# A change to a kernel

A Trainium2 kernel in Tile for eight cores. Each change is traced through the code before it is run; then its result is given, and at the end why.

## The inputs

From the reference program:

~~~python
kernel_name = 'mk_seq_postln_d1_jaxref_r8_4b2c8f'
~~~

The reference program's inputs, by name, type and shape, before any split over the cores:

~~~text
L0_attn_hidden: bfloat16 [4, 1024, 128]
L0_attn_norm1_w: bfloat16 [128]
L0_attn_norm2_w: bfloat16 [128]
L0_attn_g_wq: bfloat16 [128, 128]
L0_attn_g_kv_down: bfloat16 [128, 32]
L0_attn_g_k_up: bfloat16 [32, 32]
L0_attn_g_v_up: bfloat16 [32, 32]
L0_attn_g_wo: bfloat16 [128, 128]
L0_attn_l_wq: bfloat16 [128, 128]
L0_attn_l_wk: bfloat16 [128, 32]
L0_attn_l_wv: bfloat16 [128, 32]
L0_attn_l_wo: bfloat16 [128, 128]
L0_ffn_sg_w: bfloat16 [256, 128]
L0_ffn_su_w: bfloat16 [256, 128]
L0_ffn_sd_w: bfloat16 [128, 256]
L0_ffn_router_w: bfloat16 [8, 128]
L0_ffn_routing_bias: bfloat16 [8]
L0_ffn_wg: bfloat16 [8, 256, 128]
L0_ffn_wu: bfloat16 [8, 256, 128]
L0_ffn_wd: bfloat16 [8, 128, 256]
~~~

## The kernel

This version passes the check below. Parts that the changes do not touch are left out, as marked.

~~~python
import numpy as np
import ml_dtypes
from concourse import mybir
import concourse.bass as bass
from concourse.replica_groups import get_hbm_peer
from concourse.libnrt import (
    PhysicalAddress,
    get_dma_mask_from_physical,
    logical_to_physical_core_id,
)
F32 = mybir.dt.float32
BF = mybir.dt.bfloat16
FH = mybir.dt.float16
I32 = mybir.dt.int32
A = mybir.ActivationFunctionType
Op = mybir.AluOpType
AX = mybir.AxisListType
Pool = mybir.EngineType.Pool
S, D, HD, NG, NKV = 1024, 128, 8, 4, 4
E_N, I_N = 8, 256
QK_EPS = 1e-6
LN_EPS = 1e-5
SCALE = 1.0 / np.sqrt(8.0).astype(np.float32)
SMAX = float(8.0 * SCALE)
NEG = -30000.0
MREF = -8.0
SAFE = 1.01
def input_shard_spec():
    return {"L0_attn_hidden": (("core_a", "core_b"), None, None)}
def _consts():
    r = np.arange(128)
# ... lines 32 to 37 left out
    b["tri"] = np.tile(np.where(np.arange(64)[None, :] >= k64[:, None], 0.0, NEG), (1, 2))
    b["epsm"] = np.full((128, 128), 1e-6 / 128)
    b["onec"] = np.full((128, 1), 1.0 / 128)
    perm = np.zeros((128, 128))
    perm[kv * 32 + g * 8 + d, r] = 1.0
# ... lines 43 to 46 left out
    h = {}
    h["gmask"] = np.repeat((g[:, None] == np.arange(4)[None, :]).astype(float), 128, axis=1)
    h["lv"] = (r[:, None] // 32 == (c32 // 8)[None, :]).astype(float)
    f = {}
    f["blk8"] = (r[:, None] // 8 == r[None, :] // 8) / 8.0
    f["idf"] = np.eye(128)
    def rope(base, t, dd):
        inv = 1.0 / base ** (np.arange(0, 8, 2, dtype=np.float32) / np.float32(8))
        ang = t.astype(np.float32) * inv.astype(np.float32)[dd // 2][:, None]
        return np.cos(ang), np.sin(ang) * np.where(dd % 2 == 0, -1.0, 1.0)[:, None]
# ... lines 57 to 67 left out
    dq = qi[:, None] - tloc[None, :]
# ... lines 69 to 95 left out
        for g_ in range(4):
# ... lines 97 to 107 left out
    return b, h, f, fq, hb_b, hb_h, hb_f, hb_e
def _pack(cols, dt):
    off, parts, o = {}, [], 0
    for k, v in cols.items():
        off[k] = (o, v.shape[1])
        o += v.shape[1]
        parts.append(np.asarray(v, np.float32))
    return off, np.concatenate(parts, 1).astype(dt)
def kernel(tc, ins, outs):
    nc = tc.nc
    V, ACT, PE, GP = nc.vector, nc.scalar, nc.tensor, nc.gpsimd
# ... lines 119 to 148 left out
    ):
        wtile = cst.tile([128, 512], BF, name="wtile")
        V.memset(wtile[:], 0.0)
        od0 = pod.tile([128, 512], F32, name="od", tag="od")
        for _ in range(8):
            PE.matmul(od0[:], wtile[:, 0:128], wtile[:], start=True, stop=True)
        def load(eng, shape, dt, src, name):
            t = cst.tile(shape, dt, name=name)
            eng.dma_start(out=t[:], in_=src)
            return t
        ACT.preload_act_table_set("natural_log_exp_and_others")
        bias = cst.tile([128, 8], F32, name="bias")
        for i, v in enumerate((QK_EPS, LN_EPS, -SMAX, 1e-12, 0.0, 1.0, 1e-12, QK_EPS)):
            V.memset(bias[:, i : i + 1], v)
        b_qk, b_ln, b_mx, b_e2, b_0, b_1 = (bias[:, i : i + 1] for i in range(6))
        xt = big.tile([128, 8, 128], BF, name="xt")
        xv = x_d.rearrange("o (t p) d -> p (o t) d", p=128)
        sb = cst.tile(list(bblob.shape), BF, name="sb")
# ... lines 167 to 169 left out
        kvu = cst.tile([32, 64], BF, name="kvu")
# ... lines 171 to 177 left out
        sq_c = cst.tile([128, 2048], F32, name="sq_c")
# ... lines 179 to 186 left out
        wog = load(nc.sync, [128, 128], BF, ins["L0_attn_g_wo"][:, :], "wog")
        lwq = load(nc.sync, [128, 128], BF, ins["L0_attn_l_wq"][:, :], "lwq")
        lwkv = cst.tile([128, 64], BF, name="lwkv")
# ... lines 190 to 192 left out
        xo = big.tile([128, 4, 128], BF, name="xo")
        xs = x_d.rearrange("o (u b p) d -> (o b) p u d", b=2, p=128)
        nc.sync.dma_start(out=xo[:], in_=xs[bass.ds(hb, 1)].rearrange("o p u d -> (o p) u d"))
        xh = big.tile([32, 4, 128], BF, name="xh")
# ... lines 197 to 206 left out
        lmx = [cst.tile([128, 4, 512], BF, name=f"lmx{i}") for i in range(2)]
# ... lines 208 to 218 left out
        wgn = big.tile([128, 18, 128], BF, name="wgn")
        wun = big.tile([128, 18, 128], BF, name="wun")
        wdn = big.tile([128, 9, 256], BF, name="wdn")
# ... lines 222 to 226 left out
        nc.sync.dma_start(out=wdn[:, 0:8, :], in_=ins["L0_ffn_wd"].rearrange("e h i -> h e i"))
        def mk(tile, off):
            def get(name):
                o, n = off[name]
                return tile[:, o : o + n]
            return get
        B, H, F, Q = mk(sb, boff), mk(sh, hoff), mk(sf, foff), mk(sq_c, qoff)
        TB, TH, TF, TE = mk(stb, tbs), mk(sth, tho), mk(stf, tfo), mk(ste, teo)
# ... lines 235 to 237 left out
        bz = cst.tile([128, 1], F32, name="bz")
        neghalf = cst.tile([128, 2], F32, name="neghalf")
        V.memset(neghalf[:], -0.5)
        rbuf = [big.tile([128, 2, 160], BF, name=f"rbuf{u}") for u in range(4)]
        gat = [big.tile([128, 8, n, 128], BF, name=f"gat{i}") for i, n in enumerate((2, 2))]
        x2n = big.tile([128, 4, 128], F32, name="x2n")
        x2T = big.tile([128, 512], BF, name="x2T")
        wgT = big.tile([128, 18, 128], BF, name="wgT")
        wuT = big.tile([128, 18, 128], BF, name="wuT")
        wdT = big.tile([128, 18, 128], BF, name="wdT")
        wrot = [0]
        def wps(shape, dt=F32, t=None):
            if t is None:
                wrot[0] ^= 1
                t = wrot[0]
            return pwk.tile(shape, dt, name=f"w{t}", tag=f"w{t}")
        w1 = cst.tile([128, 1], F32, name="w1")
# ... lines 255 to 257 left out
        kvdT = cst.tile([32, 128], BF, name="kvdT")
        V.tensor_copy(kvdT[:], pk[:])
        pkv = wps([128, 64])
        PE.matmul(pkv[:], kvdT[:], kvu[:], start=True, stop=True)
        xT = big.tile([128, 1024], BF, name="xT")
        sqx = big.tile([128, 1024], BF, name="sqx")
        for h in range(2):
            pT = wps([128, 512], BF)
            for t in range(4):
                PE.transpose(pT[:, t * 128 : (t + 1) * 128], xt[:, h * 4 + t, :], ident)
            sl = slice(h * 512, (h + 1) * 512)
            if h == 0:
                V.tensor_copy(xT[:, sl], pT[:])
            else:
                ACT.copy(xT[:, sl], pT[:])
            V.tensor_tensor(sqx[:, sl], xT[:, sl], xT[:, sl], op=Op.mult)
        def swap(eng, t):
            a = t[:, 0, :].rearrange("p (a b) -> p a b", b=2)
            b = t[:, 1, :].rearrange("p (a b) -> p a b", b=2)
            eng.tensor_copy(b[:, :, 0:1], a[:, :, 1:2])
            eng.tensor_copy(b[:, :, 1:2], a[:, :, 0:1])
        def split(t, shape, nm):
            hi = cst.tile(shape, BF, name=nm + "h")
            lo = cst.tile(shape, BF, name=nm + "l")
            V.tensor_copy(hi[:], t[:])
            V.tensor_tensor(lo[:], t[:], hi[:], op=Op.subtract)
            return hi, lo
        kf = cst.tile([128, 3, 32], F32, name="kf")
        V.tensor_scalar(kf[:, 0, :], pkv[:, 0:32], w1[:], None, op0=Op.mult)
        V.tensor_scalar(kf[:, 2, :], pkv[:, 32:64], w1[:], None, op0=Op.mult)
        swap(V, kf)
        kfs = split(kf, [128, 3, 32], "kf")
        def perm_swap(wsrc, wsc, nm):
            t = cst.tile([128, 2, 128], F32, name=nm)
            V.tensor_scalar(
                t[:, 0, :].rearrange("p (g k d) -> p k g d", g=4, k=4),
                wsrc[:].rearrange("p (k g d) -> p k g d", k=4, g=4),
                wsc[:], None, op0=Op.mult,
            )
            swap(V, t)
            return t
        qf = perm_swap(wq, w1, "qf")
        qfs = split(qf, [128, 2, 128], "qf")
        nrm = cst.tile([128, 9], F32, name="nrm")
        onef = cst.tile([128, 1], F32, name="onef")
        V.memset(onef[:], 1.0)
        def norm2(ms, rs, shape, i):
            r2 = wk.tile(shape, F32, name="r2", tag="r2_%d" % (shape[-1] * len(shape)))
            GP.tensor_tensor(r2[:], rs[:], rs[:], op=Op.mult)
            V.tensor_tensor_reduce(
                r2[:], ms[:], r2[:], 1.0, 0.0, Op.mult, Op.max, nrm[:, i : i + 1]
            )
        def guard(i0, n, body):
            ind = wo.tile([128, n], F32, name=f"ind{i0}")
            V.tensor_scalar(ind[:], nrm[:, i0 : i0 + n], SAFE, None, op0=Op.is_gt)
            cnt = pls.tile([1, n], F32, name="lsp", tag="lsp")
            PE.matmul(cnt[:], onef[:], ind[:], start=True, stop=True)
            ci = wo.tile([1, 1], I32, name=f"ci{i0}")
            V.tensor_reduce(ci[:], cnt[:], axis=AX.X, op=Op.max)
            bad = nc.values_load(
                ci[0:1, 0:1], engines=(mybir.EngineType.PE, mybir.EngineType.DVE), min_val=0, max_val=128
            )
            with tc.If(bad > 0):
                body()
        def true_max(u):
            for a in range(2):
                T = 256 * u + 128 * a + 128
                mx = wo.tile([128, 8, 2], F32, name="gmx", tag="gmx")
                V.memset(mx[:], NEG)
                for g_ in range(4):
                    for l in range(2):
                        for c in range(0, T, 512):
                            w = min(512, T - c)
                            sp = wps([128, 512])
                            last = c + w == T
                            PE.matmul(
                                sp[:, 0:w].rearrange("p (j k) -> p j k", k=64), qgs[u][:, g_, 128 * a : 128 * a + 128],
                                kbd[:, c // 64 : (c + w) // 64, l, :], start=True, stop=not last,
                            )
                            if last:
                                PE.matmul(sp[:, w - 128 : w], ident, B("triq"), start=False, stop=True)
                            V.tensor_reduce(mx[:, 2 * g_ + l, c // 512 : c // 512 + 1], sp[:, 0:w], axis=AX.X, op=Op.max)
                neg = wo.tile([128, 8], F32, name="gneg", tag="gneg")
                V.tensor_reduce(neg[:], mx[:], axis=AX.X, op=Op.max)
                V.tensor_scalar(neg[:], neg[:], -1.0, None, op0=Op.mult)
                nT = wps([8, 128])
                PE.transpose(nT[:], neg[:], idf)
                nS = wo.tile([8, 128], F32, name="gnS", tag="gnS")
                V.tensor_copy(nS[:], nT[:])
                dl = wps([128, 128])
                PE.matmul(dl[:], TE("augsel")[0:8, :], nS[:], start=True, stop=True)
                for g_ in range(4):
                    rows = slice(32 * g_, 32 * g_ + 32)
                    q = qgs[u][rows, g_, 128 * a : 128 * a + 128]
                    V.tensor_tensor(q, q, dl[rows, :], op=Op.add)
        kps = wps([128, 2, 256])
        n = 0
        for i in range(2):
            for k in range(2):
                for c in range(4):
                    PE.matmul(
                        kps[32 * c : 32 * c + 32, k, :], kfs[i][:, k, :], xT[:, 256 * c : 256 * c + 256],
                        start=(i == 0 and k == 0), stop=(i == 1 and k == 1), tile_position=(0, 32 * c),
                    )
        ksq = wo.tile([128, 256], F32, name="ksq")
        ACT.activation(ksq[:], kps[:, 0, :], A.Square)
        kms = wps([128, 256])
        PE.matmul(kms[:], F("blk8"), ksq[:], start=True, stop=False)
        for c in range(4):
            PE.matmul(
                kms[32 * c : 32 * c + 32, :], B("epsm")[:, 0:32], sqx[:, 256 * c : 256 * c + 256],
                start=False, stop=True, tile_position=(0, 32 * c),
            )
        krs = wo.tile([128, 256], F32, name="krs")
        ACT.activation(krs[:], kms[:], A.Ln, bias=b_e2)
        ACT.activation(krs[:], krs[:], A.Exp, scale=-0.5)
        k1 = wo.tile([128, 256], F32, name="k1")
        k2 = wo.tile([128, 256], F32, name="k2")
        norm2(kms, krs, [128, 256], 0)
        V.tensor_tensor(k1[:], kps[:, 0, :], F("cosk"), op=Op.mult)
        V.tensor_tensor(k2[:], kps[:, 1, :], F("sink"), op=Op.mult)
        V.tensor_tensor(k1[:], k1[:], k2[:], op=Op.add)
        khat = big.tile([128, 256], FH, name="khat")
        V.tensor_tensor(khat[:], k1[:], krs[:], op=Op.mult)
        kbd = big.tile([128, 16, 2, 64], FH, name="kbd")
        def kspread(c, eng):
            p = wps([128, 2, 256])
            for kl in range(2):
                r = slice(32 * c, 32 * c + 32)
                PE.matmul(
                    p[:, kl, :], TH(f"sel{kl}")[r, :], khat[r, :], start=(kl == 0), stop=(kl == 1), tile_position=(32 * c, 0)
                )
            o = kbd[:, 4 * c : 4 * c + 4, :, :].rearrange("p j l k -> p l j k")
            i = p[:].rearrange("p l (j k) -> p l j k", k=64)
            V.tensor_tensor(o, i, TE("kaug")[:, :, None, None].to_broadcast([128, 2, 4, 64]), op=Op.add)
        qgs = [big.tile([128, 4, 256], FH, name=f"qg{u}") for u in range(4)]
        def qchain(u):
            sl = slice(u * 256, (u + 1) * 256)
            pq = wps([128, 2, 256])
            for k in range(2):
                for i in range(2):
                    PE.matmul(
                        pq[:, k, :], qfs[i][:, k, :], xT[:, sl], start=(i == 0 and k == 0), stop=(i == 1 and k == 1)
                    )
            sq = wk.tile([128, 256], F32, name="sq")
            ACT.activation(sq[:], pq[:, 0, :], A.Square)
            ms = wps([128, 256])
            PE.matmul(ms[:], F("blk8"), sq[:], start=True, stop=False)
            PE.matmul(ms[:], B("epsm"), sqx[:, sl], start=False, stop=True)
            rs = wk.tile([128, 256], F32, name="rs")
            ACT.activation(rs[:], ms[:], A.Ln, bias=b_e2)
            ACT.activation(rs[:], rs[:], A.Exp, scale=-0.5)
            t1 = wk.tile([128, 256], F32, name="t1")
            t2 = wk.tile([128, 256], F32, name="t2")
            V.tensor_tensor(t1[:], pq[:, 0, :], Q(f"cosq{u}"), op=Op.mult)
            V.tensor_tensor(t2[:], pq[:, 1, :], Q(f"sinq{u}"), op=Op.mult)
            V.tensor_tensor(t1[:], t1[:], t2[:], op=Op.add)
            qh = wk.tile([128, 256], FH, name="qh")
            V.tensor_tensor(qh[:], t1[:], rs[:], op=Op.mult)
            V.tensor_scalar(qh[:], qh[:], TE("qm"), TE("qa"), op0=Op.mult, op1=Op.add)
            norm2(ms, rs, [128, 256], 1 + u)
            V.tensor_tensor(
                qgs[u][:].rearrange("p g (a t) -> p g a t", a=2),
                qh[:].rearrange("p (a t) -> p a t", a=2)[:, None, :, :].to_broadcast([128, 4, 2, 128]),
                H("gmask").rearrange("p (g t) -> p g t", g=4)[:, :, None, :].to_broadcast([128, 4, 2, 128]),
                op=Op.mult,
            )
        vbd = big.tile([128, 16, 32], FH, name="vbd")
        def vchain():
            rp = wps([128, 16])
            for kl in range(2):
                for j in range(16):
                    PE.matmul(
                        rp[64 * kl : 64 * kl + 64, j : j + 1], sqx[:, 64 * j : 64 * j + 64], B("onec"),
                        start=(j == 0), stop=(j == 15), tile_position=(0, 64 * kl),
                    )
            rv = wo.tile([128, 16], F32, name="rv")
            ACT.activation(rv[:], rp[:], A.Ln, bias=b_qk)
            ACT.activation(rv[:], rv[:], A.Exp, scale=-0.5)
            pv = wps([128, 16, 32])
            for kl in range(2):
                for j in range(16):
                    for i in range(2):
                        PE.matmul(
                            pv[64 * kl : 64 * kl + 64, j, :], xT[:, 64 * j : 64 * j + 64], kfs[i][:, 2, :],
                            start=(j == 0 and i == 0), stop=(j == 15 and i == 1), tile_position=(0, 64 * kl),
                        )
            vt = wo.tile([128, 16, 32], F32, name="vt")
            V.tensor_tensor(vt[:], pv[:], rv[:, :, None].to_broadcast([128, 16, 32]), op=Op.mult)
            V.tensor_tensor(vt[:], vt[:], TH("vmask")[:, None, :].to_broadcast([128, 16, 32]), op=Op.mult)
            V.tensor_tensor(vbd[:], vt[:], TH("vones")[:, None, :].to_broadcast([128, 16, 32]), op=Op.add)
        qchain(0)
        kspread(0, V)
        guard(0, 2, lambda: true_max(0))
        vchain()
        for _ in range(8):
            PE.matmul(od0[:], wtile[:, 0:128], wtile[:], start=True, stop=True)
        for g_ in gat:
            GP.memset(g_[:].rearrange("p a b c -> p (a b c)").bitcast(F32), 0.0)
        with tc.collective(
            replica_groups=[list(range(8))], shared_outs=[b[:] for b in rbuf] + [g_[:] for g_ in gat], sems=6
        ) as cc:
            oTu = [big.tile([128, 2, 2, 160], BF, name=f"oTu{u}") for u in range(4)]
            V.memset(oTu[0][:, 0, :, 0:32], 0.0)
            aend, lend = {}, {}
            zt = {u0: big.tile([128, 2, 8], F32, name=f"zt{u0}") for u0 in (0, 2)}
            def attention(u):
                od = pod.tile([128, 256], F32, name="od", tag="od")
                nk = 4 * u + 4
                for j in range(nk):
                    yield
                    lo = max(0, 64 * (j - 4 * u))
                    n = 256 - lo
                    diag = j >= 4 * u
                    sp = psc.tile([128, 2, 512], F32, name="scps", tag="scps")
                    for b in range(2):
                        o = sp[:, b, 0 : 2 * n].rearrange("p (g t) -> p g t", g=2)
                        PE.matmul(o, kbd[:, j, :, :], qgs[u][:, 2 * b : 2 * b + 2, lo:256], start=True, stop=not diag)
                        if diag:
                            PE.matmul(
                                o[:, :, 0:64], ident, B("tri").rearrange("p (g t) -> p g t", g=2), start=False, stop=True
                            )
                    p = ptp.tile([128, 2, 512], FH, name="p", tag="p")
                    aend[u] = ACT.activation(p[:, :, 0 : 2 * n], sp[:, :, 0 : 2 * n], A.Exp, scale=float(SCALE))
                    for g in range(4):
                        PE.matmul(
                            od[32 * g : 32 * g + 32, lo:256], vbd[:, j, :], p[:, g // 2, (g % 2) * n : (g % 2) * n + n],
                            start=(j == 0), stop=(j == nk - 1), tile_position=(0, 32 * g),
                        )
                rc = wk.tile([128, 256], F32, name="rc")
                nm = wk.tile([128, 256], F32, name="nm")
                V.stream_shuffle(rc[:], od[:], [i ^ 16 for i in range(32)])
                V.tensor_scalar(nm[:], od[:], own[:, 0:1], None, op0=Op.mult)
                V.tensor_scalar(rc[:], rc[:], own[:, 0:1], own[:, 1:2], op0=Op.mult, op1=Op.add)
                if u == 3:
                    V.reciprocal(rc[:], rc[:])
                else:
                    ACT.activation(rc[:], rc[:], A.Ln, bias=b_0)
                    ACT.activation(rc[:], rc[:], A.Exp, scale=-1.0)
                of = wk.tile([128, 256], F32, name="of")
                V.tensor_tensor(of[:], nm[:], rc[:], op=Op.mult)
                of2 = of[:].rearrange("p (h t) -> p h t", h=2)
                V.tensor_copy(oTu[u][:, :, 0, 32:160], of2)
                V.tensor_tensor(oTu[u][:, :, 1, 32:160], of2, oTu[u][:, :, 0, 32:160], op=Op.subtract)
                GP.tensor_copy(oTu[u][:, 1, :, 0:32], oTu[u][:, 0, :, 128:160])
                if u > 0:
                    GP.tensor_copy(oTu[u][:, 0, :, 0:32], oTu[u - 1][:, 1, :, 128:160])
                for arm in tc.SwitchCoreId([Pool], n=128):
                    peer = get_hbm_peer(arm.pa)
                    ph = 1 - (arm.logical % 2)
                    cc.remote_dma(
                        rbuf[u][:], oTu[u][:, ph, :, :], remote_sem=cc.sems[u],
                        pid=peer.peer_pid, routing_id=peer.peer_routing_id, dma_engine_mask=peer.peer_dma_mask,
                    )
                cc.wait_inc(cc.sems[u], 16, acquire=[rbuf[u][:]])
            def local(u0, nu, gate=None):
                nb = 5 * nu
                def wl(shape, dt=F32, t=None):
                    return wps(shape, dt, t)
                def wt(shape, dt, nm):
                    return (wk, wo)[nu - 1].tile(shape, dt, name=nm, tag=f"{nm}_{nu}")
                def tab(nm, w):
                    return TF(nm)[:, u0 * w : (u0 + nu) * w]
                om = wk.tile([128, 2, nu, 160], BF, name="om", tag=f"om{nu}")
# ... lines 522 to 534 left out
                sx1 = wt([128, nu, 160], BF, "sx1")
                V.tensor_copy(x1h[:], x1[:])
                ACT.activation(sx1[:], x1[:], A.Square)
                V.tensor_tensor(x1l[:], x1[:], x1h[:], op=Op.subtract)
                qk = []
                for nm, w_, t0, w in (("k", lks, 0, 160), ("q", lqs, 32, 128)):
                    pa, pb = wl([128, nu, w]), wl([128, nu, w])
                    for k, q in ((0, pa), (1, pb)):
                        for m, (wi, xx) in enumerate(((0, x1h), (1, x1h), (0, x1l))):
                            PE.matmul(q[:], w_[wi][:, k, :], xx[:, :, t0:160], start=(m == 0), stop=(m == 2))
                    sq2 = wt([128, nu, w], F32, "sq2" + nm)
                    a1 = wt([128, nu, w], F32, "a1" + nm)
                    a2 = wt([128, nu, w], F32, "a2" + nm)
                    ACT.activation(sq2[:], pa[:], A.Square)
                    V.tensor_tensor(a1[:], pa[:], tab("cosl" + nm, w).rearrange("p (v t) -> p v t", v=nu), op=Op.mult)
                    V.tensor_tensor(a2[:], pb[:], tab("sinl" + nm, w).rearrange("p (v t) -> p v t", v=nu), op=Op.mult)
                    ms2 = pls.tile([128, nu, w], F32, name="lsp", tag="lsp")
                    PE.matmul(ms2[:], F("blk8"), sq2[:], start=True, stop=False)
                    PE.matmul(ms2[:], B("epsm"), sx1[:, :, t0:160], start=False, stop=True)
                    rs2 = wt([128, nu, w], F32, "rs2" + nm)
                    ACT.activation(rs2[:], ms2[:], A.Ln, bias=b_e2)
                    ACT.activation(rs2[:], rs2[:], A.Exp, scale=-0.5)
                    V.tensor_tensor(a1[:], a1[:], a2[:], op=Op.add)
                    norm2(ms2, rs2, [128, nu, w], 5 + u0 + len(qk))
                    o = wt([128, nu, w], FH, "lq" + nm)
                    V.tensor_tensor(o[:], a1[:], rs2[:], op=Op.mult)
                    qk.append(o)
                kk, qq = qk
                lkb = wt([128, nb, 4, 32], FH, "lkb")
                km = H("kmask4").rearrange("p (v k) -> p v k", v=4)
                V.tensor_tensor(
                    lkb[:],
                    kk[:].rearrange("p v (b k) -> p (v b) k", k=32)[:, :, None, :].to_broadcast([128, nb, 4, 32]),
                    km[:, None, :, :].to_broadcast([128, nb, 4, 32]),
                    op=Op.mult,
                )
                qg = wt([128, 4, nu, 128], FH, "qg")
                V.tensor_tensor(
                    qg[:], qq[:, None, :, :].to_broadcast([128, 4, nu, 128]),
                    H("gmask").rearrange("p (g t) -> p g t", g=4)[:, :, None, :].to_broadcast([128, 4, nu, 128]), op=Op.mult,
                )
                def true_lmax():
                    for v in range(nu):
                        qm = TB("qmask0") if u0 + v == 0 else TB("qmask")
                        mx = wo.tile([128, 16, 2], F32, name="lmx_", tag="lmx_")
                        for g_ in range(4):
                            for h, (b0, b1) in enumerate(((0, 3), (3, 5))):
                                w = 128 * (b1 - b0)
                                sp = wps([128, 512])
                                PE.matmul(
                                    sp[:, 0:w], qg[:, g_, v, :],
                                    lkb[:, 5 * v + b0 : 5 * v + b1, :, :].rearrange("p b v k -> p (b v k)"),
                                    start=True, stop=False,
                                )
                                PE.matmul(sp[:, 0:w], ident, qm[:, 128 * b0 : 128 * b1], start=False, stop=True)
                                V.tensor_reduce(
                                    mx[:, 4 * g_ : 4 * g_ + 4, h],
                                    sp[:, 0:w].rearrange("p (b v k) -> p v b k", v=4, k=32), axis=AX.XY, op=Op.max,
                                )
                        neg = wo.tile([128, 16], F32, name="lneg", tag="lneg")
                        V.tensor_reduce(neg[:], mx[:], axis=AX.X, op=Op.max)
                        V.tensor_scalar(neg[:], neg[:], -1.0, None, op0=Op.mult)
                        nT = wps([16, 128])
                        PE.transpose(nT[:], neg[:], idf)
                        nS = wo.tile([16, 128], F32, name="lnS", tag="lnS")
                        V.tensor_copy(nS[:], nT[:])
                        for hh in range(2):
                            rt = wo.tile([16, 512], F32, name="lrt", tag="lrt")
                            t0 = 64 * hh
                            for co, n, qs in ((0, 32, t0), (128, 64, t0), (384, 32, t0 + 32)):
                                V.tensor_tensor(
                                    rt[:, co : co + 4 * n].rearrange("p (g t) -> p g t", g=4),
                                    nS[:, None, qs : qs + n].to_broadcast([16, 4, n]),
                                    F("g16")[0:16, :, None].to_broadcast([16, 4, n]), op=Op.mult,
                                )
                            mp = wps([128, 512])
                            PE.matmul(mp[:], F("l16")[0:16, :], rt[:], start=True, stop=True)
                            o = lmx[u0 // 2][:, 2 * v + hh, :]
                            V.tensor_tensor(o, o, mp[:], op=Op.add)
                guard(5 + u0, 2, true_lmax)
                pr_ = wl([128, nb, 33])
                for kv_ in range(4):
                    for kb in range(nb):
                        c0 = 32 * (kb % 5)
                        for m, (xx, wi) in enumerate(((x1h, 0), (x1h, 1), (x1l, 0))):
                            PE.matmul(
                                pr_[32 * kv_ : 32 * kv_ + 32, kb, 0:32], xx[:, kb // 5, c0 : c0 + 32], lvs[wi][:],
                                start=(kb == 0 and m == 0), stop=False, tile_position=(0, 32 * kv_),
                            )
                        PE.matmul(
                            pr_[32 * kv_ : 32 * kv_ + 32, kb, 32:33], sx1[:, kb // 5, c0 : c0 + 32], B("onec"),
                            start=False, stop=(kb == nb - 1), tile_position=(0, 32 * kv_),
                        )
                rl = wt([128, nb], F32, "rl")
                ACT.activation(rl[:], pr_[:, :, 32], A.Ln, bias=b_qk)
                ACT.activation(rl[:], rl[:], A.Exp, scale=-0.5)
                lvt = wt([128, nb, 32], F32, "lvt")
                V.tensor_tensor(lvt[:], pr_[:, :, 0:32], rl[:, :, None].to_broadcast([128, nb, 32]), op=Op.mult)
                lvb = wt([128, nb, 32], FH, "lvb")
                V.tensor_tensor(lvb[:], lvt[:], H("lv")[:, None, :].to_broadcast([128, nb, 32]), op=Op.mult)
                lod = wl([128, 2, 128 * nu])
                tl_ = wrot[0]
                def pvs(v, hh, p, regs):
                    for m, (kb, co, n, qs) in enumerate((regs[1], regs[0], regs[2])):
                        for g in range(4):
                            g2 = (g + 2) % 4
                            rhs = p[:, co + g * n : co + g * n + n]
                            fl = dict(
                                start=(v == 0 and hh == 0 and m == 0 and g < 2),
                                stop=(v == nu - 1 and hh == 1 and m == 2 and g >= 2),
                            )
                            q0 = 128 * v + qs
                            PE.matmul(
                                lod[32 * g : 32 * g + 32, 0, q0 : q0 + n], lvb[:, kb, :], rhs,
                                tile_position=(0, 32 * g), **fl,
                            )
                            PE.matmul(
                                lod[32 * g2 : 32 * g2 + 32, 1, q0 : q0 + n], H("lv"), rhs,
                                tile_position=(0, 32 * g2), **fl,
                            )
                def scores(v, hh, sp):
                    PE.matmul(sp, ident, lmx[u0 // 2][:, 2 * v + hh, :], start=True, stop=False)
                    k0, t0 = 5 * v + 2 * hh, 64 * hh
                    regs = [(k0, 0, 32, t0), (k0 + 1, 128, 64, t0), (k0 + 2, 384, 32, t0 + 32)]
                    for m, (kb, co, n, qs) in enumerate(regs):
                        PE.matmul(
                            sp[:, co : co + 4 * n].rearrange("p (g t) -> p g t", g=4), lkb[:, kb, :, :],
                            qg[:, :, v, qs : qs + n], start=False, stop=(m == 2),
                        )
                    return regs
                if u0 == 0:
                    for v in range(nu):
                        for hh in range(2):
                            sp = pls.tile([128, 512], F32, name="lsp", tag="lsp") if hh == 0 else wl([128, 512], F32, 1 - tl_)
                            regs = scores(v, hh, sp[:])
                            p = ptp.tile([128, 512], FH, name="lp", tag="lp")
                            ACT.activation(p[:], sp[:], A.Exp, scale=float(SCALE))
                            pvs(v, hh, p, regs)
                else:
                    for v in range(nu):
                        sp = psc.tile([128, 2, 512], F32, name="scps", tag="scps")
                        rg = [scores(v, hh, sp[:, hh, :]) for hh in range(2)]
                        p = ptp.tile([128, 2, 512], FH, name="p", tag="p")
# ... lines 678 to 743 left out
            def wtrans(njobs):
                for _ in range(njobs):
                    if not wjobs:
                        return
                    dst, si, ks = wjobs.pop(0)
                    pt_ = pls.tile([128, 512], BF, name="lsp", tag="lsp")
                    for m, k in enumerate(ks):
                        src = (wgn[:, k, :], wun[:, k, :], wdn[:, k // 2, (k % 2) * 128 : (k % 2) * 128 + 128])[si]
                        PE.transpose(pt_[:, m * 128 : (m + 1) * 128], src, ident)
                    V.tensor_copy(
                        dst[:, ks[0] : ks[0] + len(ks), :].rearrange("p a b -> p (a b)"), pt_[:, 0 : 128 * len(ks)]
                    )
            def run(gen, n=None):
                k = 0
                for _ in gen:
                    k += 1
                    if n is not None and k > n:
                        return
            run(attention(0))
            qchain(1)
            kspread(1, V)
            guard(2, 1, lambda: true_max(1))
            w2 = cst.tile([128, 1], F32, name="w2")
            V.tensor_copy(w2[:], w2b[:])
            lqs = split(perm_swap(lwq, w2, "lqf"), [128, 2, 128], "lqs")
            lkf = cst.tile([128, 2, 128], F32, name="lkf")
            for g in range(4):
                V.tensor_scalar(lkf[:, 0, 32 * g : 32 * g + 32], lwkv[:, 0:32], w2[:], None, op0=Op.mult)
            swap(GP, lkf)
            lks = split(lkf, [128, 2, 128], "lks")
            lvf = cst.tile([128, 32], F32, name="lvf")
            V.tensor_scalar(lvf[:], lwkv[:, 32:64], w2[:], None, op0=Op.mult)
            lvs = split(lvf, [128, 32], "lvs")
            wop = []
            for nm, w in (("wogp", wog), ("wolp", wol)):
                pp = wps([128, 128])
                PE.matmul(pp[:], B("perm"), w[:], start=True, stop=True)
                t = cst.tile([128, 128], BF, name=nm)
                V.tensor_copy(t[:], pp[:])
                wop.append(t)
            wogp, wolp = wop
            rwf = cst.tile([128, 8], F32, name="rwf")
            V.tensor_copy(rwf[:], rwb[:])
            rbias = cst.tile([128, 8], F32, name="rbias")
            V.tensor_copy(rbias[:], rbias_b[:])
            wtrans(3)
            run(attention(1))
            qchain(2)
            kspread(2, V)
            qchain(3)
            kspread(3, V)
            guard(3, 2, lambda: (true_max(2), true_max(3)))
            wtrans(4)
            a2 = attention(2)
            run(a2, 3)
            local(0, 2)
            wtrans(4)
            run(a2)
            a3 = attention(3)
            wtrans(4)
            run(a3)
            groups = ((0, 2), (2, 2))
            outb = [big.tile([128, nu, 128], BF, name=f"outb{i}") for i, (u0, nu) in enumerate(groups)]
            def moe(gi, silu, banks):
                u0, nu = groups[gi]
                n_ = 128 * nu
                ts = slice(128 * u0, 128 * u0 + n_)
                zf = wk.tile([128, nu, 128], F32, name="zf", tag=f"zf{nu}")
                for n, e in enumerate([8] + list(range(8))):
                    bk = banks[n % len(banks)]
                    if bk == "w":
                        gt, ut = wps([128, 2, n_], F32, 0)[:], wps([128, 2, n_], F32, 1)[:]
                    else:
                        gu = psc.tile([128, 2, 2, 256], F32, name="scps", tag="scps")
# ... lines 818 to 822 left out
                    sl_ = wk.tile([128, 2, n_], BF, name="sl_", tag=f"sl{nu}")
                    h_ = wk.tile([128, 2, n_], BF, name="h_", tag=f"h{nu}")
                    if silu:
                        last = ACT.activation(sl_[:], gt, A.Silu)
                    else:
                        sg = wk.tile([128, 2, n_], F32, name="sg", tag=f"sg{nu}")
# ... lines 829 to 833 left out
                    yp = (pod, pls)[n % 2].tile(
# ... lines 835 to 849 left out
                st4 = wk.tile([128, nu, 6], F32, name="st4", tag=f"st4{nu}")
                mv4 = wk.tile([128, nu, 2], F32, name="mv4", tag=f"mv4{nu}")
# ... lines 852 to 854 left out
                r4 = wk.tile([128, nu], F32, name="r4", tag=f"r4{nu}")
# ... lines 856 to 861 left out
                for arm in tc.SwitchCoreId([Pool], n=128):
# ... lines 863 to 871 left out
                    else:
# ... lines 873 to 876 left out
                        cc.wait_inc(cc.sems[4 + gi], tot, acquire=[gat[gi][:]])
                return last
            with tc.issue_after(aend[3].ins):
                t1_ = ACT.preload_act_table_set("silu_and_others")
            with tc.issue_after(t1_.ins):
                la = moe(0, True, "ss")
            with tc.issue_after(la.ins):
                t2_ = ACT.preload_act_table_set("natural_log_exp_and_others")
            with tc.issue_after(t2_.ins):
                local(2, 2)
            with tc.issue_after(lend[0].ins):
                t3_ = ACT.preload_act_table_set("silu_and_others")
            with tc.issue_after(t3_.ins):
                moe(1, True, "ssw")
        for gi, (u0, nu) in enumerate(groups):
            ov = out_d.rearrange("b (u h p) d -> h p b u d", u=4, h=2)[:, :, :, u0 : u0 + nu, :]
            nc.sync.dma_start(out=ov[0][:, 0, :, :], in_=outb[gi][:])
            for b in range(4):
                for h in range(2):
                    if b == 0 and h == 0:
                        continue
                    eng = (nc.sync, nc.scalar)[(2 * b + h) % 2]
                    eng.dma_start(out=ov[h][:, b, :, :], in_=gat[gi][:, 2 * b + h, :, :])
~~~

## The check

Each version is built for the chip and then run in the instruction-level simulator with its race detector on. The run must end, and the outputs must be finite and agree with the reference within bounds. A version can fail by a data race, a semaphore race, a deadlock, NaN or inf, wrong values, a read of memory that it has not written, or a refusal by the build. The simulator fills memory that was never written with NaN and refuses most reads of bytes that still belong to an earlier tile. Tile gives a tile its slot at its first write; tiles of one tag take their slots in the order in which the code first writes them, while other ready work may be reordered; a deadlock over slots is found when the kernel is built.

## Change 1, to the kernel above

~~~diff
--- before.py
+++ after.py
@@ -24,7 +24,7 @@
 SMAX = float(8.0 * SCALE)
 NEG = -30000.0
 MREF = -8.0
-SAFE = 1.01
+LIM = 1.0e3
 def input_shard_spec():
     return {"L0_attn_hidden": (("core_a", "core_b"), None, None)}
 def _consts():
@@ -259,6 +259,7 @@
         V.tensor_copy(kvdT[:], pk[:])
         pkv = wps([128, 64])
         PE.matmul(pkv[:], kvdT[:], kvu[:], start=True, stop=True)
+        chk = cst.tile([128, 8], F32, name="chk")
         xT = big.tile([128, 1024], BF, name="xT")
         sqx = big.tile([128, 1024], BF, name="sqx")
         for h in range(2):
@@ -270,7 +271,9 @@
                 V.tensor_copy(xT[:, sl], pT[:])
             else:
                 ACT.copy(xT[:, sl], pT[:])
-            V.tensor_tensor(sqx[:, sl], xT[:, sl], xT[:, sl], op=Op.mult)
+            V.tensor_tensor_reduce(
+                sqx[:, sl], xT[:, sl], xT[:, sl], 1.0, 0.0, Op.mult, Op.max, chk[:, h : h + 1]
+            )
         def swap(eng, t):
             a = t[:, 0, :].rearrange("p (a b) -> p a b", b=2)
             b = t[:, 1, :].rearrange("p (a b) -> p a b", b=2)
@@ -298,27 +301,23 @@
             return t
         qf = perm_swap(wq, w1, "qf")
         qfs = split(qf, [128, 2, 128], "qf")
-        nrm = cst.tile([128, 9], F32, name="nrm")
         onef = cst.tile([128, 1], F32, name="onef")
         V.memset(onef[:], 1.0)
-        def norm2(ms, rs, shape, i):
-            r2 = wk.tile(shape, F32, name="r2", tag="r2_%d" % (shape[-1] * len(shape)))
-            GP.tensor_tensor(r2[:], rs[:], rs[:], op=Op.mult)
-            V.tensor_tensor_reduce(
-                r2[:], ms[:], r2[:], 1.0, 0.0, Op.mult, Op.max, nrm[:, i : i + 1]
-            )
-        def guard(i0, n, body):
+        def absmax(i, t):
+            V.tensor_reduce(chk[:, i : i + 1], t, axis=AX.X, op=Op.max, apply_absolute_value=True)
+        def flag(i0, n, engines):
             ind = wo.tile([128, n], F32, name=f"ind{i0}")
-            V.tensor_scalar(ind[:], nrm[:, i0 : i0 + n], SAFE, None, op0=Op.is_gt)
+            V.tensor_scalar(ind[:], chk[:, i0 : i0 + n], LIM, None, op0=Op.is_gt)
             cnt = pls.tile([1, n], F32, name="lsp", tag="lsp")
             PE.matmul(cnt[:], onef[:], ind[:], start=True, stop=True)
             ci = wo.tile([1, 1], I32, name=f"ci{i0}")
             V.tensor_reduce(ci[:], cnt[:], axis=AX.X, op=Op.max)
-            bad = nc.values_load(
-                ci[0:1, 0:1], engines=(mybir.EngineType.PE, mybir.EngineType.DVE), min_val=0, max_val=128
-            )
-            with tc.If(bad > 0):
-                body()
+            return nc.values_load(ci[0:1, 0:1], engines=engines, min_val=0, max_val=128)
+        E_ = mybir.EngineType
+        V.tensor_scalar(chk[:, 0:2], chk[:, 0:2], 1.0 / LIM, None, op0=Op.mult)
+        absmax(2, qf[:].rearrange("p a b -> p (a b)"))
+        absmax(3, kf[:].rearrange("p a b -> p (a b)"))
+        bad = flag(0, 4, (E_.PE, E_.DVE, E_.Activation))
         def true_max(u):
             for a in range(2):
                 T = 256 * u + 128 * a + 128
@@ -346,10 +345,8 @@
                 V.tensor_copy(nS[:], nT[:])
                 dl = wps([128, 128])
                 PE.matmul(dl[:], TE("augsel")[0:8, :], nS[:], start=True, stop=True)
-                for g_ in range(4):
-                    rows = slice(32 * g_, 32 * g_ + 32)
-                    q = qgs[u][rows, g_, 128 * a : 128 * a + 128]
-                    V.tensor_tensor(q, q, dl[rows, :], op=Op.add)
+                q = dq[:, u, 128 * a : 128 * a + 128]
+                V.tensor_tensor(q, q, dl[:], op=Op.add)
         kps = wps([128, 2, 256])
         n = 0
         for i in range(2):
@@ -373,7 +370,6 @@
         ACT.activation(krs[:], krs[:], A.Exp, scale=-0.5)
         k1 = wo.tile([128, 256], F32, name="k1")
         k2 = wo.tile([128, 256], F32, name="k2")
-        norm2(kms, krs, [128, 256], 0)
         V.tensor_tensor(k1[:], kps[:, 0, :], F("cosk"), op=Op.mult)
         V.tensor_tensor(k2[:], kps[:, 1, :], F("sink"), op=Op.mult)
         V.tensor_tensor(k1[:], k1[:], k2[:], op=Op.add)
@@ -390,6 +386,8 @@
             o = kbd[:, 4 * c : 4 * c + 4, :, :].rearrange("p j l k -> p l j k")
             i = p[:].rearrange("p l (j k) -> p l j k", k=64)
             V.tensor_tensor(o, i, TE("kaug")[:, :, None, None].to_broadcast([128, 2, 4, 64]), op=Op.add)
+        dq = big.tile([128, 4, 256], FH, name="dq")
+        GP.tensor_copy(dq[:].rearrange("p u t -> p (u t)"), TE("qa").to_broadcast([128, 1024]))
         qgs = [big.tile([128, 4, 256], FH, name=f"qg{u}") for u in range(4)]
         def qchain(u):
             sl = slice(u * 256, (u + 1) * 256)
@@ -414,8 +412,9 @@
             V.tensor_tensor(t1[:], t1[:], t2[:], op=Op.add)
             qh = wk.tile([128, 256], FH, name="qh")
             V.tensor_tensor(qh[:], t1[:], rs[:], op=Op.mult)
-            V.tensor_scalar(qh[:], qh[:], TE("qm"), TE("qa"), op0=Op.mult, op1=Op.add)
-            norm2(ms, rs, [128, 256], 1 + u)
+            return qh
+        def qspread(u, qh):
+            V.scalar_tensor_tensor(qh[:], qh[:], TE("qm"), dq[:, u, :], op0=Op.mult, op1=Op.add)
             V.tensor_tensor(
                 qgs[u][:].rearrange("p g (a t) -> p g a t", a=2),
                 qh[:].rearrange("p (a t) -> p a t", a=2)[:, None, :, :].to_broadcast([128, 4, 2, 128]),
@@ -446,10 +445,15 @@
             V.tensor_tensor(vt[:], pv[:], rv[:, :, None].to_broadcast([128, 16, 32]), op=Op.mult)
             V.tensor_tensor(vt[:], vt[:], TH("vmask")[:, None, :].to_broadcast([128, 16, 32]), op=Op.mult)
             V.tensor_tensor(vbd[:], vt[:], TH("vones")[:, None, :].to_broadcast([128, 16, 32]), op=Op.add)
-        qchain(0)
+        q0 = qchain(0)
+        vchain()
+        with tc.If(bad > 0):
+            for u in range(4):
+                kspread(u, V)
+                qspread(u, qchain(u))
+                true_max(u)
+        qspread(0, q0)
         kspread(0, V)
-        guard(0, 2, lambda: true_max(0))
-        vchain()
         for _ in range(8):
             PE.matmul(od0[:], wtile[:, 0:128], wtile[:], start=True, stop=True)
         for g_ in gat:
@@ -555,7 +559,6 @@
                     ACT.activation(rs2[:], ms2[:], A.Ln, bias=b_e2)
                     ACT.activation(rs2[:], rs2[:], A.Exp, scale=-0.5)
                     V.tensor_tensor(a1[:], a1[:], a2[:], op=Op.add)
-                    norm2(ms2, rs2, [128, nu, w], 5 + u0 + len(qk))
                     o = wt([128, nu, w], FH, "lq" + nm)
                     V.tensor_tensor(o[:], a1[:], rs2[:], op=Op.mult)
                     qk.append(o)
@@ -573,6 +576,26 @@
                     qg[:], qq[:, None, :, :].to_broadcast([128, 4, nu, 128]),
                     H("gmask").rearrange("p (g t) -> p g t", g=4)[:, :, None, :].to_broadcast([128, 4, nu, 128]), op=Op.mult,
                 )
+                pr_ = wl([128, nb, 33])
+                for kv_ in range(4):
+                    for kb in range(nb):
+                        c0 = 32 * (kb % 5)
+                        for m, (xx, wi) in enumerate(((x1h, 0), (x1h, 1), (x1l, 0))):
+                            PE.matmul(
+                                pr_[32 * kv_ : 32 * kv_ + 32, kb, 0:32], xx[:, kb // 5, c0 : c0 + 32], lvs[wi][:],
+                                start=(kb == 0 and m == 0), stop=False, tile_position=(0, 32 * kv_),
+                            )
+                        PE.matmul(
+                            pr_[32 * kv_ : 32 * kv_ + 32, kb, 32:33], sx1[:, kb // 5, c0 : c0 + 32], B("onec"),
+                            start=False, stop=(kb == nb - 1), tile_position=(0, 32 * kv_),
+                        )
+                rl = wt([128, nb], F32, "rl")
+                ACT.activation(rl[:], pr_[:, :, 32], A.Ln, bias=b_qk)
+                ACT.activation(rl[:], rl[:], A.Exp, scale=-0.5)
+                lvt = wt([128, nb, 32], F32, "lvt")
+                V.tensor_tensor(lvt[:], pr_[:, :, 0:32], rl[:, :, None].to_broadcast([128, nb, 32]), op=Op.mult)
+                lvb = wt([128, nb, 32], FH, "lvb")
+                V.tensor_tensor(lvb[:], lvt[:], H("lv")[:, None, :].to_broadcast([128, nb, 32]), op=Op.mult)
                 def true_lmax():
                     for v in range(nu):
                         qm = TB("qmask0") if u0 + v == 0 else TB("qmask")
@@ -611,27 +634,9 @@
                             PE.matmul(mp[:], F("l16")[0:16, :], rt[:], start=True, stop=True)
                             o = lmx[u0 // 2][:, 2 * v + hh, :]
                             V.tensor_tensor(o, o, mp[:], op=Op.add)
-                guard(5 + u0, 2, true_lmax)
-                pr_ = wl([128, nb, 33])
-                for kv_ in range(4):
-                    for kb in range(nb):
-                        c0 = 32 * (kb % 5)
-                        for m, (xx, wi) in enumerate(((x1h, 0), (x1h, 1), (x1l, 0))):
-                            PE.matmul(
-                                pr_[32 * kv_ : 32 * kv_ + 32, kb, 0:32], xx[:, kb // 5, c0 : c0 + 32], lvs[wi][:],
-                                start=(kb == 0 and m == 0), stop=False, tile_position=(0, 32 * kv_),
-                            )
-                        PE.matmul(
-                            pr_[32 * kv_ : 32 * kv_ + 32, kb, 32:33], sx1[:, kb // 5, c0 : c0 + 32], B("onec"),
-                            start=False, stop=(kb == nb - 1), tile_position=(0, 32 * kv_),
-                        )
-                rl = wt([128, nb], F32, "rl")
-                ACT.activation(rl[:], pr_[:, :, 32], A.Ln, bias=b_qk)
-                ACT.activation(rl[:], rl[:], A.Exp, scale=-0.5)
-                lvt = wt([128, nb, 32], F32, "lvt")
-                V.tensor_tensor(lvt[:], pr_[:, :, 0:32], rl[:, :, None].to_broadcast([128, nb, 32]), op=Op.mult)
-                lvb = wt([128, nb, 32], FH, "lvb")
-                V.tensor_tensor(lvb[:], lvt[:], H("lv")[:, None, :].to_broadcast([128, nb, 32]), op=Op.mult)
+                yield
+                with tc.If(badl > 0):
+                    true_lmax()
                 lod = wl([128, 2, 128 * nu])
                 tl_ = wrot[0]
                 def pvs(v, hh, p, regs):
@@ -760,12 +765,12 @@
                     if n is not None and k > n:
                         return
             run(attention(0))
-            qchain(1)
+            qspread(1, qchain(1))
             kspread(1, V)
-            guard(2, 1, lambda: true_max(1))
             w2 = cst.tile([128, 1], F32, name="w2")
             V.tensor_copy(w2[:], w2b[:])
-            lqs = split(perm_swap(lwq, w2, "lqf"), [128, 2, 128], "lqs")
+            lqf = perm_swap(lwq, w2, "lqf")
+            lqs = split(lqf, [128, 2, 128], "lqs")
             lkf = cst.tile([128, 2, 128], F32, name="lkf")
             for g in range(4):
                 V.tensor_scalar(lkf[:, 0, 32 * g : 32 * g + 32], lwkv[:, 0:32], w2[:], None, op0=Op.mult)
@@ -786,17 +791,24 @@
             V.tensor_copy(rwf[:], rwb[:])
             rbias = cst.tile([128, 8], F32, name="rbias")
             V.tensor_copy(rbias[:], rbias_b[:])
+            absmax(4, lqf[:].rearrange("p a b -> p (a b)"))
+            absmax(5, lkf[:].rearrange("p a b -> p (a b)"))
+            absmax(6, lvf[:])
+            absmax(7, wog[:])
+            badl = flag(2, 6, (E_.PE, E_.DVE))
             wtrans(3)
             run(attention(1))
-            qchain(2)
+            qspread(2, qchain(2))
             kspread(2, V)
-            qchain(3)
+            qspread(3, qchain(3))
             kspread(3, V)
-            guard(3, 2, lambda: (true_max(2), true_max(3)))
             wtrans(4)
             a2 = attention(2)
             run(a2, 3)
-            local(0, 2)
+            l0 = local(0, 2)
+            run(l0, 1)
+            run(a2, 7)
+            run(l0)
             wtrans(4)
             run(a2)
             a3 = attention(3)
@@ -883,7 +895,7 @@
             with tc.issue_after(la.ins):
                 t2_ = ACT.preload_act_table_set("natural_log_exp_and_others")
             with tc.issue_after(t2_.ins):
-                local(2, 2)
+                run(local(2, 2))
             with tc.issue_after(lend[0].ins):
                 t3_ = ACT.preload_act_table_set("silu_and_others")
             with tc.issue_after(t3_.ins):
~~~

### Trace

1. The hunks in order.
- `SAFE` gives way to `LIM = 1.0e3`.
- `chk`, a [128, 8] F32 tile in `cst`, is added.
- `sqx` is written by `tensor_tensor_reduce`, with the accumulator into `chk[:, h : h + 1]`.
- `nrm`, `norm2` and `guard` go; `absmax` and `flag` come, and `bad` is loaded on PE, DVE and Activation.
- `true_max` adds `dl` to `dq[:, u, ...]` instead of to `qgs[u]`.
- `dq`, [128, 4, 256] FH in `big`, is filled by GP. `qchain` returns `qh`; `qspread` finishes the work.
- The prologue becomes qchain(0), vchain, one `If` over four u, qspread(0, q0), kspread(0).
- In `local`, the `pr_`/`lvb` block moves above `true_lmax`, then come `yield` and `If(badl > 0)`.
- The drivers change: columns 4 to 7 of `chk`, `badl`, and `run` over `local`.

2. Who writes `chk` before each read? Columns 0 and 1 come from the loop at h = 0 and 1, and are then scaled in place by 1/LIM. Column 2 comes from `absmax(2, qf...)`, column 3 from `absmax(3, kf...)`. `flag(0, 4, ...)` reads 0:4, all four written. `flag(2, 6, ...)` reads 2:8, and columns 4, 5, 6, 7 are written by `lqf`, `lkf`, `lvf` and `wog` just above it. No column is read unwritten.

3. Are the sources of `absmax` whole? `kf` rows 0 and 2 are written by the two `tensor_scalar` lines and row 1 by `swap(V, kf)`. `qf` row 0 is the permuted product, row 1 the swap. `lkf` row 0 is written in four pieces of 32 for g = 0..3, row 1 by `swap(GP, lkf)`. `lvf` and `wog` are whole. All reads are covered; GP to DVE order on `lkf` is a tracked tile dependency.

4. Does `sqx` still hold x squared? The op is `Op.mult` with scale 1.0, seed 0.0 and reduction `Op.max`. The old call used the same argument order but never read its elementwise output. Here `sqx` feeds `epsm` and `onec`, so the product must be the elementwise output. That follows from naming out and accumulator separately: `chk` is the F32 accumulator. The accumulation is a max into F32, so no low-precision sum is formed. Both inputs are the same SBUF slice starting at partition 0, one quadrant.

5. What are the thresholds? Column 0 holds max x squared times 1e-3 and is compared with 1e3, so |x| > 1000 sets it. Columns 2 to 7 are plain magnitudes above 1000. For inputs of ordinary size the count is 0 and neither `If` body runs. The old test compared ms times rs squared with 1.01, which likewise was a safety path; the base form of the scores is unchanged.

6. Is the normal value the same? Before: qh = qh*qm + qa with `TE("qa")` as a per-partition scalar, written to FH. Now `dq` holds qa rounded to FH, then `scalar_tensor_tensor(qh, qh, TE("qm"), dq[:, u, :])`. The values of qa and qm are in the left-out `_consts`. Where qm is 0 the result is round(qa) both ways; where qa is 0 it is qh*qm both ways. The aug-row layout (`augsel`, `kaug`) points to exactly those two cases. The first operands are SBUF at partition 0, and the scalar is [P, 1].

7. Who writes `dq` first? `GP.tensor_copy(..., TE("qa").to_broadcast([128, 1024]))` fills 4*256 = 1024 columns, so all of it. GpSimd touches only SBUF here. `TE("qa")` was legal as a scalar, hence one column, so a size-1 dim is stretched. `ste` is loaded earlier, as its other uses require.

8. The `If` body by hand. u = 0: kspread(0), qchain(0), qspread(0), true_max(0), where T = 128 then 256, reading kbd blocks 0..3. u = 3: T reaches 1024, blocks 0..15, all spread by u = 0..3. Engines used are PE, DVE and ACT; `bad` is loaded on these three. No GP remains since `norm2` is gone. `dl` is one PSUM input, `q` one SBUF input, so the DVE add is legal. If the body is skipped, kspread 0..3 and qspread 0..3 outside still write everything that attention reads.

9. Can slots lock? `q0` lives in `wk` tag `qh` from before the `If` until `qspread(0, q0)` after it, which also needs `dq`, written by the `If`. Inside, four more `qh` tiles are made. With one buffer the first would wait on a release that comes after the block: deadlock. With two or more, q0 keeps one slot and each inner `qh` is freed by its own `qspread` before the next u takes it from the free pool. The `bufs` of `wk` is in left-out lines. `(wk, wo)[nu - 1]` and the one-off names in `wo` suggest `wk` is the rotating pool, but this is not closed by a printed line; it is the open risk.

10. PSUM `w0`/`w1` across the `If`: the tiles of qchain(0) (`pq`, `ms`) and vchain (`rp`, `pv`) have their last readers before it. Inside, at most `pq` and `ms` live together, on two different tags; `p`, `sp`, `nT`, `dl` follow and are consumed in order. No working PSUM tile is held across the block.

11. `local` as a generator. It has one `yield`; earlier it was called plainly, so no left-out line can hold another. run(a2, 3) returns on the fourth yield, with j = 0..2 emitted. run(l0, 1): the first yield gives k = 1, and 1 > 1 is false, so the loop resumes and `local` ends there. run(a2, 7) returns on the eighth further yield, the twelfth in total, before j = 11 (nk = 12). run(l0) finds an exhausted generator and does nothing. run(a2) emits j = 11 and the tail. The hoped-for interleave is lost, but the emission is complete and `lend` gets set. `run(local(2, 2))` also drains fully.

12. The moved `pr_` block reads `x1h`, `x1l`, `sx1`, `lvs`, all made earlier in `local` or before it. `lvt` and `lvb` are ready before `lod`. `true_lmax` takes 2*(8 + 1 + 2) = 22 `wps` tiles, an even number, so `lod` lands on the tag opposite to `pr_`, and `tl_` is read after `lod`. The sp at `1 - tl_` uses the former `pr_` tag, whose readers are done.

13. `badl` is built before either `local` and used in both; its body uses PE and DVE, the two engines named. `flag` takes an `lsp` slot and frees it at its own reduce. Waits tied to the removed blocks are Tile's own, so none are orphaned. The removed `r2` tags free at least 3.25 KiB against 2 KiB plus 32 bytes of growth.

14. Weighing: no certain fault stands. The riskiest access is the `qh` tile held over the `If` (step 9), harmless if `wk` has two buffers; after that, the now-used elementwise output of `tensor_tensor_reduce`. The expected failure, if any, would be a slot deadlock at build. The forecast is a pass.

Verdict before the run: it passes the check (chance of passing: 77 in 100).

### Result

The version deadlocked.

~~~text
concourse.bass_interp.DeadlockException: Deadlock detected!
Tile qh_487 (needed by I-464, BassTileConditionalBlock from kernel.py::450) is waiting for a slot of tag 'qh' (without tag= or offset=, a tile's tag is its name) of pool 'wk' (bufs=2); only 1 of that tag's slots is held (by qh_357), but this control-flow block can't start until as many are free as its body uses.
If the tiles on a line above must be live at the same time, raise bufs= for their tag or give some of them another tag.
Core 0, ins I-1017, InstTensorScalarPtr from kernel.py::417 deadlocked waiting for instruction I-578, InstTensorTensor from kernel.py::349 to complete in instruction I-1017
Core 0, ins I-1017, InstTensorScalarPtr from kernel.py::417 deadlocked waiting for instruction I-534, InstTensorTensor from kernel.py::349 to complete in instruction I-1017
Core 0, ins I-1018, InstTensorTensor from kernel.py::418 deadlocked waiting for instruction I-554, InstMatmult from kernel.py::332 to complete in instruction I-1018
Core 0, ins I-1018, InstTensorTensor from kernel.py::418 deadlocked waiting for instruction I-510, InstMatmult from kernel.py::332 to complete in instruction I-1018
Core 0, ins I-1018, InstTensorTensor from kernel.py::418 deadlocked waiting for instruction I-1017, InstTensorScalarPtr from kernel.py::417 to complete in instruction I-1018
Core 0, ins I-1018, InstTensorTensor from kernel.py::418 deadlocked waiting for instruction I-490, InstTensorTensor from kernel.py::418 to complete in instruction I-1018
Core 0, ins I-1018, InstTensorTensor from kernels/tile_own
~~~

## Trying a fix

Step 9 names the tile, but two buffers do not save it: `wk` has bufs=2, `q0` (qh_357) holds one `qh` slot, and the block I-464, whose first `qh` is qh_487, needs both free before it starts. `q0` is released only by `qspread(0, q0)`, I-1017 and I-1018, behind the block.

~~~diff
--- before.py
+++ after.py
@@ -390,5 +390,5 @@
         GP.tensor_copy(dq[:].rearrange("p u t -> p (u t)"), TE("qa").to_broadcast([128, 1024]))
         qgs = [big.tile([128, 4, 256], FH, name=f"qg{u}") for u in range(4)]
-        def qchain(u):
+        def qchain(u, nm="qh"):
             sl = slice(u * 256, (u + 1) * 256)
             pq = wps([128, 2, 256])
@@ -411,5 +411,5 @@
             V.tensor_tensor(t2[:], pq[:, 1, :], Q(f"sinq{u}"), op=Op.mult)
             V.tensor_tensor(t1[:], t1[:], t2[:], op=Op.add)
-            qh = wk.tile([128, 256], FH, name="qh")
+            qh = wk.tile([128, 256], FH, name=nm)
             V.tensor_tensor(qh[:], t1[:], rs[:], op=Op.mult)
             return qh
@@ -446,5 +446,5 @@
             V.tensor_tensor(vt[:], vt[:], TH("vmask")[:, None, :].to_broadcast([128, 16, 32]), op=Op.mult)
             V.tensor_tensor(vbd[:], vt[:], TH("vones")[:, None, :].to_broadcast([128, 16, 32]), op=Op.add)
-        q0 = qchain(0)
+        q0 = qchain(0, "qh0")
         vchain()
         with tc.If(bad > 0):
~~~

`q0` gets the tag `qh0`, which the block never uses, so both `qh` slots are free at its start. `sq`, `rs`, `t1`, `t2` and the PSUM tiles made before it have all their readers before it. The new tag takes 2 * 512 bytes per partition, less than the removed `r2` tags gave back. The second block holds no tile of a tag its body uses, since `pr_` is consumed before it. What stays open is a value fault or a later build fault that the deadlock hid. Chance of passing: 84 in 100.

The patched version passed the check.

The run confirms that the separate tag ends the deadlock in the check; the patched version was not run on a chip. The patch cures the fault. `q0` still stays live across the block, and nothing of the change is undone; the cost is 1 KiB per partition. No second fault appeared. Still to mend, though not for correctness, is `run(l0, 1)`, which finishes `local` instead of pausing at its `yield`, as step 11 found.

## Why change 1 failed

What decides is a rule printed in the message itself: a control-flow block "can't start until as many are free as its body uses". The four inner chains count together, up to the tag's two slots. The same lines as straight code could have rotated through the one that remained. Before the change, `qchain(0)` finished with its `qh` ahead of `guard`, and `true_max` in the guarded body allocated none.

On a chip. The build stops while the instructions are being ordered, so no program exists and nothing reaches a chip.

The trace in hindsight. Step 9 found the right tile and the right later consumer, then judged: "With two or more, q0 keeps one slot and each inner `qh` is freed by its own `qspread` before the next u takes it from the free pool." That assumed that the `If` can start before as many of the tag's slots are free as its body uses. Tile schedules an `If` as a discrete unit, not interleaved with outside instructions, and that should have raised the doubt. The later `qspread(0, q0)` cannot move ahead of the block either: it reads `dq[:, 0, :]` and writes `qgs[0]`, and the body writes both. Step 14 repeated the mistake as "harmless if `wk` has two buffers".

Step 13's "at least 3.25 KiB" freed is right as a lower bound: the tags `r2_512`, `r2_480` and `r2_384` give 1 + 1.25 + 1 KiB per buffer, and with bufs=2 it is 6.5 KiB. That leaves room for the second buffer pair that the patched version adds.

To carry over. When a change keeps a tile live across an `If` whose body allocates the same tag, count the slots the whole body uses as needed at once at its start, and check whether the held tile's last reader depends on that block.
